# Graph layers, quantised feed-forward, masked attention and a small digit MLP

A Trainium2 kernel in raw Bass, and a series of changes to it. Each change is traced through the code, then its result is given.

The kernel keeps `x` in SBUF as `x_all` and works through `UNITS` units of `UB` = 2 batch entries. A first loop normalises rows on the vector engine, multiplies by the adjacency and the graph weights on the tensor engine, and adds the bias on `pool`. A second loop quantises the rows for the feed-forward, computes masked relations with their norms, and adds the attention; `sp` then stores the outer columns of each unit. Last, `mlp_block` gathers marked rows into slots with `sel`, runs the MLP through the PSUM banks of `MAIN`, `RB` and `LAST`, and sums the digits it finds into `digit`, block 0 always and later blocks under an `If`. There are no automatic dependencies: every order between engines comes from a semaphore count, and the order between dependent instructions of one engine from a semaphore count or a drain, except that matmuls complete in program order.

## The inputs

The reference program's inputs, by name, type and shape:

~~~text
x: float32 [32, 256, 256]
adj: float32 [256, 256]
L0_gnn_weight: float32 [256, 256]
L0_gnn_bias: float32 [256]
L0_ffn_weight: float32 [256, 256]
L1_gnn_Wq: float32 [256, 256]
L1_gnn_Wk: float32 [256, 256]
L1_gnn_Wv: float32 [256, 256]
L1_ffn_W: float32 [7, 160, 160]
L1_ffn_b: float32 [7, 160]
~~~

## The kernel

This version passes the check below. Parts that the changes do not touch are left out, as marked.

~~~python
from contextlib import ExitStack
import concourse.bass as bass
from concourse import mybir
from concourse.alu_op_type import AluOpType as ALU
ACT = mybir.ActivationFunctionType
AX = mybir.AxisListType
F32 = mybir.dt.float32
BF16 = mybir.dt.bfloat16
I32 = mybir.dt.int32
P = 128
EPS = 1e-5
FP8_MAX = 448.0
AMAX_FLOOR = 1e-12
MAGIC_SHIFT = float(1 << 20)
MIN_NORMAL = 2.0 ** -6
EXPONENT_BITS = 0x7F800000
HALF_BIT = 0x00400000
INT_MAGIC = float(1 << 23)
MARK_COL, MUL_COL, OPCODE_COL = 0, 1, 29
NIBBLES_COL, NIBBLES = 64, 4
OUTPUT_COL, OUTPUT_W = 128, 32
NIB = 16
GE_A, GE_B, GE_OP, GE_RESULT = 0, 1, 30, 2
N_POS_USED = 2
def mlp_columns(layers, ge):
    rem, hid = ge - P, layers - 2
    chunks = P // rem
    widths = {"sq": hid * (2 * P + rem), "rm": hid * chunks * P, "in": N_POS_USED * (P + rem),
              "out_m": rem, "out_r": P, "b_main": layers, "b_rem": layers, "b_out": 1}
    at, start = {}, 0
    for name, width in widths.items():
        at[name] = slice(start, start + width)
        start += width
    return at, start
def adj_ffn_kernel(nc, x, adj, adj_turned, gnn_w, gnn_b, ffn_w, wq, wk, wv_turned, mlp, layers, ge, out):
    B, N, D = x.shape
    LAYERS, GE = layers, ge
    NT = N // P
    DT = D // P
    TILES = B * NT
    UB = 2
    UT = UB * NT
    UNITS = B // UB
    UW = UT * D
    BW = NT * D
    REM = GE - P
    CHUNKS = P // REM
    CW = 512
    SLOTS = CW * CHUNKS // N_POS_USED // P
    HALF = SLOTS // 2
    BLOCKS = TILES // SLOTS
    HID = LAYERS - 2
    RELUS = LAYERS - 1
    NF = NIBBLES + 1
    x_rows = x.rearrange("b (h p) d -> p (b h) d", p=P)
    out_rows = out.rearrange("b (h p) d -> p (b h) d", p=P)
    with ExitStack() as ctx:
        def sb(name, shape, dt=F32):
            return ctx.enter_context(nc.sbuf_tensor(name, shape, dt))
        def sem(name):
            return ctx.enter_context(nc.semaphore(name))
# ... lines 62 to 84 left out
        w6_m, w6_r = mlp_sb[:, at["out_m"]], mlp_sb[:, at["out_r"]]
        b_main, b_rem, b_out = mlp_sb[:, at["b_main"]], mlp_sb[:, at["b_rem"]], mlp_sb[:, at["b_out"]]
        iota_slot = sb("iota_slot", [P, TILES])
        iota_down = sb("iota_down", [P, NIBBLES * NIB])
# ... lines 89 to 94 left out
        buf_2 = sb("buf_2", [P, UW])
        buf_3 = sb("buf_3", [P, UW])
        buf_4 = sb("buf_4", [P, UW])
        buf_5 = sb("buf_5", [P, UW])
        q_rows = sb("q_rows", [P, UT, D], BF16)
        q_t = sb("q_t", [P, UB, DT, N], BF16)
# ... lines 101 to 114 left out
        psum = ctx.enter_context(nc.psum_tensor("psum", [P, 8, 512], F32))
        bias_bc = q_rows[:, 0:2, :].rearrange("p t d -> p (t d)").bitcast(F32)
        def tiles(buf):
            return buf[:].rearrange("p (t d) -> p t d", d=D)
        xn_a = [tiles(buf_n), tiles(buf_1)]
        y_t = [b[:].rearrange("p (b e n) -> p b e n", b=UB, e=DT) for b in (buf_2, buf_3)]
        xn_b = tiles(buf_n)
        xn_t = buf_1[:].rearrange("p (e b n) -> p e b n", e=DT, b=UB)
        qk_t = buf_2[:].rearrange("p (e b n) -> p e b n", e=DT, b=UB)
        v_sb = buf_3[:].rearrange("p (b m d) -> p b m d", b=UB, m=NT)
        rel_t = buf_4[:].rearrange("p (b m n) -> p b m n", b=UB, m=NT)
        rel_sq = buf_5[:].rearrange("p (b m n) -> p b m n", b=UB, m=NT)
        hit = wq_sb[:].rearrange("p e d -> p (e d)")[:, 0:UT * NIBBLES * NIB].rearrange("p (t i) -> p t i", t=UT)
        code = wk_sb[:].rearrange("p e d -> p (e d)")[:, 0:TILES * NIBBLES].rearrange("p (t g) -> p t g", g=NIBBLES)
        feats = gnn_w_sb[:].rearrange("p e d -> p (e d)")[:, 0:NF * TILES].rearrange("p (f t) -> p f t", f=NF)
        free = ffn_w_sb[:].rearrange("p e d -> p (e d)")
        mask = free[:, 0:2 * TILES].rearrange("p (a t) -> p a t", a=2)
        pos, slot_of, spread_r = (free[:, i * TILES:(i + 1) * TILES] for i in (2, 3, 4))
        digit = free[:, 5 * TILES:(5 + N_POS_USED) * TILES].rearrange("p (t a) -> p t a", a=N_POS_USED)
        f_rows = buf_w[:].rearrange("p (s f) -> p s f", f=P)
        f_t = buf_m[:].rearrange("p (h c) -> p h c", h=2)
        hid = [buf_1[:, 0:CW], buf_1[:, CW:2 * CW], buf_2[:, 0:CW], buf_2[:, CW:2 * CW]]
        hid_r = [buf_3[:, 0:CW], buf_5[:, 0:CW]]
        last_sb = buf_3[:, CW:2 * CW]
        sel = buf_4[:, 0:SLOTS * TILES].rearrange("p (s t) -> p s t", s=SLOTS)
        prod = buf_4[:, SLOTS * TILES:2 * SLOTS * TILES]
        onehot = xn_all[:, 0:TILES * OUTPUT_W // D, :].rearrange("p a b -> p (a b)")
        def unit(buf, k):
            return buf[:, bass.ds(UT * k, UT), :] if not isinstance(k, int) else buf[:, UT * k:UT * (k + 1), :]
        def half(buf, k, b):
            t = UT * k + NT * b
            return buf[:, bass.ds(t, NT), :] if not isinstance(k, int) else buf[:, t:t + NT, :]
        def column(buf, k):
            return buf[:, bass.ds(k, 1)] if not isinstance(k, int) else buf[:, k:k + 1]
        def after(k, first=0):
            return k >= first if isinstance(k, int) else True
        x_loaded = [sem("x_loaded_even"), sem("x_loaded_odd")]
        adj_loaded, gnn_loaded, ffn_loaded = sem("adj_loaded"), sem("gnn_loaded"), sem("ffn_loaded")
        att_loaded, mlp_loaded = sem("att_loaded"), sem("mlp_loaded")
        consts_ready, zeros_ready = sem("consts_ready"), sem("zeros_ready")
# ... lines 155 to 172 left out
        att_done, x3_added = sem("att_done"), sem("x3_added")
        hits_ready, codes_ready, base_ready = sem("hits_ready"), sem("codes_ready"), sem("base_ready")
        base_left, base_right, output_stored = sem("base_left"), sem("base_right"), sem("output_stored")
        f_zeroed, mask_step, feats_step, slots_step = sem("f_zeroed"), sem("mask_step"), sem("feats_step"), sem("slots_step")
        counted, most_ready, most_int = sem("counted"), sem("most_ready"), sem("most_int")
        selected, product, f_ready = sem("selected"), sem("product"), sem("f_ready")
        f_turned, f_t_ready = sem("f_turned"), sem("f_t_ready")
        main_done = [sem(f"main{c}_done") for c in range(CHUNKS)]
        hid_ready = [sem(f"hid{c}_ready") for c in range(CHUNKS)]
        rem_done, hid_r_ready = sem("rem_done"), sem("hid_r_ready")
        last_done, last_ready, last_turned = sem("last_done"), sem("last_ready"), sem("last_turned")
        clip_step, spread_step, spread_sum = sem("clip_step"), sem("spread_step"), sem("spread_sum")
        digit_zeroed, digit_ready, final_step, final_ready = (
            sem("digit_zeroed"), sem("digit_ready"), sem("final_step"), sem("final_ready"))
        waited = {}
        def stand_alone(engine, name):
            if name not in waited:
                waited[name] = sem(f"waited_{name}")
            engine.sem_inc(waited[name], 1)
        Y, G = (1, 2), (3, 4)
        QT, QK, FFN, VB, REL, XT, ATT, SS = 0, (1, 2), (3, 4), (5, 6), (1, 2), (3, 4), (5, 6), 7
        PREP = 7
        MAIN, RB, LAST, FT = (1, 2, 3, 4), 5, 0, (6, 7)
        block = ctx.enter_context(nc.Block())
        @block.sync
        def _(sp):
            for par in range(2):
                sp.dma_start(unit(x_all, par), unit(x_rows, par)).then_inc(x_loaded[par], 16)
            with sp.Fori(1, UNITS // 2) as j:
                for par in range(2):
                    sp.wait_ge(x_loaded[par], 16 * j)
                    stand_alone(sp, "sp")
                    sp.dma_start(unit(x_all, 2 * j + par), unit(x_rows, 2 * j + par)).then_inc(x_loaded[par], 16)
            def store(k):
                sp.wait_ge(base_ready, k + 1)
                stand_alone(sp, "sp")
                if after(k, 1):
                    sp.wait_ge(base_left, 16 * k)
                    sp.wait_ge(base_right, 16 * k)
                stand_alone(sp, "sp")
                sp.dma_start(unit(out_rows, k)[:, :, 0:OUTPUT_COL],
                             unit(x_all, k)[:, :, 0:OUTPUT_COL]).then_inc(base_left, 16)
                sp.dma_start(unit(out_rows, k)[:, :, OUTPUT_COL + OUTPUT_W:D],
                             unit(x_all, k)[:, :, OUTPUT_COL + OUTPUT_W:D]).then_inc(base_right, 16)
            store(0)
            with sp.Fori(1, UNITS) as k:
                store(k)
            sp.wait_ge(final_ready, 1)
            sp.dma_start(out_rows[:, :, OUTPUT_COL:OUTPUT_COL + OUTPUT_W],
                         x_all[:, :, OUTPUT_COL:OUTPUT_COL + OUTPUT_W]).then_inc(output_stored, 16)
            sp.wait_ge(base_left, 16 * UNITS)
            sp.wait_ge(base_right, 16 * UNITS)
            sp.wait_ge(output_stored, 16)
        @block.gpsimd
        def _(pool):
            pool.memset(ident[:], 0.0).then_inc(zeros_ready, 1)
            pool.wait_ge(zeros_ready, 1)
            pool.affine_select(out=ident[:], in_=ident[:], compare_op=ALU.not_equal, fill=1.0, base=0,
                               pattern=[[-1, P]], channel_multiplier=1).then_inc(ident_ready, 1)
            pool.memset(eps[:], EPS)
            pool.memset(ones[:], 1.0).then_inc(consts_ready, 1)
            pool.wait_ge(ident_ready, 1)
            pool.tensor_copy(ident_bf[:], ident[:]).then_inc(consts_ready, 1)
            pool.iota(iota_slot[:], [[1, TILES]], base=1, channel_multiplier=0, allow_small_or_imprecise_dtypes=True)
            pool.iota(iota_down[:], [[0, NIBBLES], [-1, NIB]], base=NIB, channel_multiplier=0,
                      allow_small_or_imprecise_dtypes=True)
            pool.iota(iota_up[:], [[1, NIB]], base=1, channel_multiplier=0,
                      allow_small_or_imprecise_dtypes=True).then_inc(consts_ready, 1)
            pool.wait_ge(gnn_loaded, 32)
            def add_bias(k):
                pool.wait_ge(ln_rows[0], k + 1)
                pool.tensor_tensor(unit(x_all, k), unit(x_all, k),
                                   bias_bc.unsqueeze(1).to_broadcast([P, UT, D]), ALU.add).then_inc(bias_added, 1)
            with pool.Fori(0, UNITS) as k:
                add_bias(k)
            pool.wait_ge(amax_parts, 2)
            pool.partition_all_reduce(amax[:], amax_p[:], P, bass.bass_isa.ReduceOp.max).then_inc(amax_ready, 1)
            with pool.Fori(0, UNITS) as k:
                pool.wait_ge(ln_rows[3], k + 1)
                pool.tensor_tensor(unit(x_all, k), unit(x_all, k), unit(xn_all, k), ALU.add).then_inc(base_ready, 1)
            pool.memset(buf_w[:], 0.0).then_inc(f_zeroed, 1)
            pool.wait_ge(counted, 1)
            pool.partition_all_reduce(most[:], pos[:, TILES - 1:TILES], P, bass.bass_isa.ReduceOp.max).then_inc(most_ready, 1)
        @block.scalar
        def _(act):
            def load(dst, src, s):
                act.dma_start(dst, src).then_inc(s, 16)
            def rows(w):
                return w.rearrange("(t p) d -> p t d", p=P)
# ... lines 262 to 269 left out
            def root(n, k, src=None):
                act.wait_ge(ln_moments[n], k + 1)
                act.activation(std[:, n], mv[:, n % 2, :, 1], ACT.Sqrt, bias=eps[:, 0:1]).then_inc(ln_std[n], 1)
            act.wait_ge(consts_ready, 1)
            root(0, 0)
            def phase_a(k, par, last=False):
                if not last:
                    root(0, k + 1)
                for b in range(UB):
                    act.wait_ge(y_done, UB * k + b + 1)
                    act.copy(y_t[par][:, b].rearrange("p e n -> p (e n)"), psum[:, Y[b], :]).then_inc(y_moved, 1)
                if after(k, 1):
                    root(1, k - 1)
# ... lines 283 to 292 left out
            def scale_up(k):
                if after(k, 1):
                    act.wait_ge(q_ready, k)
                act.activation(buf_w[:], unit(xn_all, k).rearrange("p t d -> p (t d)"), ACT.Copy,
                               scale=fscale_up[:, 0:1]).then_inc(scaled_ready, 1)
            def move_q(k):
                act.wait_ge(q_turned, k + 1)
                act.copy(q_t[:].rearrange("p b e n -> p (b e n)"), psum[:, QT, :].bitcast(BF16)).then_inc(q_t_ready, 1)
            def move_xt(k):
                for b in range(UB):
                    act.wait_ge(xt_turned, UB * k + b + 1)
                    act.copy(xn_t[:, :, b, :], psum[:, XT[b], :].rearrange("p (e n) -> p e n", e=DT)).then_inc(xt_moved, 1)
            def move_qk(k):
                for e in range(DT):
                    act.wait_ge(qk_done, DT * k + e + 1)
                    act.copy(qk_t[:, e].rearrange("p b n -> p (b n)"), psum[:, QK[e], :]).then_inc(qk_moved, 1)
            def move_v(k, b):
                act.wait_ge(v_done, UB * k + b + 1)
                act.copy(v_sb[:, b].rearrange("p m d -> p (m d)"), psum[:, VB[b], :]).then_inc(v_moved, 1)
            def square_rel(k):
                for b in range(UB):
                    act.wait_ge(rel_masked, UB * k + b + 1)
                    act.activation(rel_sq[:, b], rel_t[:, b], ACT.Square).then_inc(sq_ready, 1)
            def root_norm(k):
                act.wait_ge(ss_done, k + 1)
                act.activation(std[:, 0], psum[:, SS, 0:UT], ACT.Sqrt).then_inc(norm_ready, 1)
# ... lines 319 to 324 left out
            def phase_b(k, final=None):
                nxt = final is None or final < UNITS - 1
                nxt2 = final is None or final < UNITS - 2
                if nxt:
                    move_q(k + 1)
                if after(k, 1):
                    root(3, k - 1)
                move_qk(k)
# ... lines 333 to 345 left out
            phase_b(UNITS - 2, UNITS - 2)
            phase_b(UNITS - 1, UNITS - 1)
            root(3, UNITS - 1)
            act.wait_ge(mlp_loaded, 16)
            def relu(dst, src, bias, s):
                act.activation(dst, src, ACT.Relu, bias=bias).then_inc(s, 1)
            def mlp_block(j):
                for h in range(2):
                    act.wait_ge(f_turned, 2 * j + h + 1)
                    act.copy(f_t[:, h, :], psum[:, FT[h], :]).then_inc(f_t_ready, 1)
                for l in range(RELUS):
                    act.wait_ge(rem_done, RELUS * j + l + 1)
                    relu(hid_r[l % 2], psum[:, RB, :], b_rem[:, l:l + 1], hid_r_ready)
                    for c in range(0, CHUNKS, 2):
                        act.wait_ge(main_done[c], RELUS * j + l + 1)
                        relu(hid[c], psum[:, MAIN[c], :], b_main[:, l:l + 1], hid_ready[c])
                act.wait_ge(last_done, j + 1)
                act.activation(last_sb, psum[:, LAST, :], ACT.Identity, bias=b_out[:, 0:1]).then_inc(last_ready, 1)
            mlp_block(0)
            act.wait_ge(most_int, 1)
            n = act.value_load(most_i[0:1, 0:1])
            with act.Fori(1, BLOCKS) as j:
                with act.If(SLOTS * j < n):
                    mlp_block(j)
        @block.tensor
        def _(pe):
            pe.wait_ge(adj_loaded, 16)
            pe.wait_ge(gnn_loaded, 32)
            def y_part(k, par):
                pe.wait_ge(ln_rows[0], k + 1)
                for b in range(UB):
                    if after(k, 1):
                        pe.wait_ge(y_moved, UB * (k - 1) + b + 1)
                    for e in range(DT):
                        for m in range(NT):
                            mm = pe.matmul(psum[:, Y[b], e * N:(e + 1) * N],
                                           xn_a[par][:, b * NT + m, e * P:(e + 1) * P], adj_t[:, m, :],
                                           start=m == 0, stop=m == NT - 1)
                    mm.then_inc(y_done, 1)
            def gnn_part(k, par):
                for b in range(UB):
                    pe.wait_ge(y_moved, UB * k + b + 1)
                    if after(k, 1):
                        pe.wait_ge(x1_added, UB * (k - 1) + b + 1)
                    for h in range(NT):
                        for e in range(DT):
                            mm = pe.matmul(psum[:, G[b], h * D:(h + 1) * D],
                                           y_t[par][:, b, e, h * P:(h + 1) * P], gnn_w_sb[:, e, :],
                                           start=e == 0, stop=e == DT - 1)
                    mm.then_inc(gnn_done, 1)
# ... lines 396 to 398 left out
            with pe.Fori(1, UNITS // 2) as j:
                for par in range(2):
                    y_part(2 * j + par, par)
                    gnn_part(2 * j + par - 1, 1 - par)
            gnn_part(UNITS - 1, 1)
            pe.wait_ge(att_loaded, 64)
# ... lines 405 to 409 left out
            def turn_q(k):
                pe.wait_ge(q_ready, k + 1)
                if after(k, 1):
                    pe.wait_ge(q_t_ready, k)
                bank = psum[:, QT, :].bitcast(BF16)
                for b in range(UB):
                    for e in range(DT):
                        for m in range(NT):
                            at = ((b * DT + e) * NT + m) * P
                            mm = pe.transpose(bank[:, at:at + P], q_rows[:, b * NT + m, e * P:(e + 1) * P], ident_bf[:])
                mm.then_inc(q_turned, 1)
            def ffn(k):
                pe.wait_ge(q_t_ready, k + 1)
                for b in range(UB):
                    if after(k, 1):
                        pe.wait_ge(xt_moved, UB * (k - 1) + b + 1)
                    for h in range(NT):
                        for e in range(DT):
                            mm = pe.matmul(psum[:, FFN[b], h * D:(h + 1) * D], q_t[:, b, e, h * P:(h + 1) * P],
                                           ffn_wq[:, e, :], start=e == 0, stop=e == DT - 1)
                    mm.then_inc(ffn_done, 1)
            def turn_x(k):
                pe.wait_ge(ln_rows[2], k + 1)
                for b in range(UB):
                    for e in range(DT):
                        for m in range(NT):
                            at = (e * NT + m) * P
                            mm = pe.transpose(psum[:, XT[b], at:at + P], xn_b[:, b * NT + m, e * P:(e + 1) * P], ident[:])
                    mm.then_inc(xt_turned, 1)
            def qk(k):
                pe.wait_ge(xt_moved, UB * (k + 1))
                for o in range(DT):
                    if after(k, 1):
                        pe.wait_ge(rel_masked, UB * (k - 1) + o + 1)
                    for e in range(DT):
                        mm = pe.matmul(psum[:, QK[o], :], qk_w[:, e, o * P:(o + 1) * P],
                                       xn_t[:, e].rearrange("p b n -> p (b n)"), start=e == 0, stop=e == DT - 1)
                    mm.then_inc(qk_done, 1)
            def values(k):
                for b in range(UB):
                    if after(k, 1):
                        pe.wait_ge(x3_added, UB * (k - 1) + b + 1)
                    for m in range(NT):
                        for e in range(DT):
                            mm = pe.matmul(psum[:, VB[b], m * D:(m + 1) * D], xn_t[:, e, b, m * P:(m + 1) * P],
                                           wv_t[:, e, :], start=e == 0, stop=e == DT - 1)
                    mm.then_inc(v_done, 1)
            def relations(k):
                pe.wait_ge(qk_moved, DT * (k + 1))
                for b in range(UB):
                    for m in range(NT):
                        for e in range(DT):
                            mm = pe.matmul(psum[:, REL[b], m * N:(m + 1) * N], xn_t[:, e, b, m * P:(m + 1) * P],
                                           qk_t[:, e, b, :], start=e == 0, stop=e == DT - 1)
                    mm.then_inc(rel_done, 1)
            def attend(k):
                for b in range(UB):
                    pe.wait_ge(rel_masked, UB * k + b + 1)
                    pe.wait_ge(v_moved, UB * k + b + 1)
                    for h in range(NT):
                        for m in range(NT):
                            mm = pe.matmul(psum[:, ATT[b], h * D:(h + 1) * D], rel_t[:, b, m, h * P:(h + 1) * P],
                                           v_sb[:, b, m, :], start=m == 0, stop=m == NT - 1)
                    mm.then_inc(att_done, 1)
            def sum_squares(k):
                pe.wait_ge(sq_ready, UB * (k + 1))
                if after(k, 1):
                    pe.wait_ge(norm_ready, k)
                for b in range(UB):
                    for h in range(NT):
                        for m in range(NT):
                            mm = pe.matmul(psum[:, SS, b * NT + h:b * NT + h + 1], rel_sq[:, b, m, h * P:(h + 1) * P],
                                           ones[:, 0:1], start=m == 0, stop=m == NT - 1)
                mm.then_inc(ss_done, 1)
# ... lines 484 to 490 left out
            turn_x(0)
            def phase_b(k, last=False):
                if not last:
                    turn_q(k + 1)
                qk(k)
                if not last:
                    ffn(k + 1)
                values(k)
                relations(k)
                if not last:
                    turn_x(k + 1)
                attend(k)
                sum_squares(k)
            phase_b(0)
            with pe.Fori(1, UNITS - 1) as k:
                phase_b(k)
            phase_b(UNITS - 1, last=True)
            pe.wait_ge(mlp_loaded, 16)
            def mlp_block(j):
                pe.wait_ge(f_ready, j + 1)
                for h in range(2):
                    for s in range(HALF):
                        mm = pe.transpose(psum[:, FT[h], s * P:(s + 1) * P], f_rows[:, h * HALF + s, :], ident[:])
                    mm.then_inc(f_turned, 1)
                for c in range(CHUNKS):
                    if c % 2 == 0:
                        pe.wait_ge(f_t_ready, 2 * j + c // 2 + 1)
                    pe.matmul(psum[:, MAIN[c], :], w_in_m[:, c % 2, :], f_t[:, c // 2, :],
                              start=True, stop=True).then_inc(main_done[c], 1)
                for c in range(CHUNKS):
                    mm = pe.matmul(psum[REM * c:REM * (c + 1), RB, :], w_in_r[:, c % 2, :], f_t[:, c // 2, :],
                                   start=True, stop=True)
                mm.then_inc(rem_done, 1)
                for l in range(1, HID + 1):
                    done = RELUS * j + l
                    def from_main(c):
                        pe.wait_ge(hid_ready[c], done)
                        pe.matmul(psum[:, MAIN[c], :], w_mm[:, l - 1, :], hid[c], start=True, stop=False)
                    for c in range(CHUNKS - 1):
                        from_main(c)
                    pe.wait_ge(hid_r_ready, done)
                    pe.wait_ge(hid_ready[CHUNKS - 1], done)
                    for c in range(CHUNKS):
                        pe.matmul(psum[REM * c:REM * (c + 1), RB, :], w_mr[:, l - 1, :], hid[c],
                                  start=True, stop=False, skip_group_check=True)
                    pe.matmul(psum[:, RB, :], w_rr[:, l - 1, :], hid_r[(l - 1) % 2], start=False, stop=True,
                              skip_group_check=True).then_inc(rem_done, 1)
                    from_main(CHUNKS - 1)
                    for c in range(CHUNKS):
                        pe.matmul(psum[:, MAIN[c], :], w_rm[:, l - 1, c, :], hid_r[(l - 1) % 2],
                                  start=False, stop=True).then_inc(main_done[c], 1)
                for c in range(CHUNKS):
                    pe.wait_ge(hid_ready[c], RELUS * (j + 1))
                    pe.matmul(psum[REM * c:REM * (c + 1), LAST, :], w6_m[:], hid[c],
                              start=True, stop=False, skip_group_check=True)
                pe.wait_ge(hid_r_ready, RELUS * (j + 1))
                pe.matmul(psum[:, LAST, :], w6_r[:], hid_r[HID % 2], start=False, stop=True,
                          skip_group_check=True).then_inc(last_done, 1)
                pe.wait_ge(last_ready, j + 1)
                for s in range(HALF):
                    mm = pe.transpose(psum[:, FT[0], s * P:(s + 1) * P], last_sb[:, s * P:(s + 1) * P], ident[:])
                mm.then_inc(last_turned, 1)
            mlp_block(0)
            pe.wait_ge(most_int, 1)
            n = pe.value_load(most_i[0:1, 0:1])
            with pe.Fori(1, BLOCKS) as j:
                with pe.If(SLOTS * j < n):
                    mlp_block(j)
        @block.vector
        def _(dve):
            def moments(n, k):
                stand_alone(dve, "dve")
                for i in range(UT):
                    ins = dve.bn_stats(stats[:, n % 2, i], tile_of(x_all, k, i))
                ins.then_inc(ln_stats[n], 1)
                dve.wait_ge(ln_stats[n], k + 1)
                stand_alone(dve, "dve")
                for i in range(UT):
                    ins = dve.bn_aggr(mv[:, n % 2, i], stats[:, n % 2, i])
                ins.then_inc(ln_moments[n], 1)
            def tile_of(buf, k, i):
                return buf[:, UT * k + i, :]
            def normalise(n, k, dst):
                dve.wait_ge(ln_std[n], k + 1)
                dve.reciprocal(rstd[:, n], std[:, n]).then_inc(ln_rstd[n], 1)
                dve.wait_ge(ln_rstd[n], k + 1)
                for i in range(UT):
                    ins = dve.tensor_scalar(dst(i), tile_of(x_all, k, i), mv[:, n % 2, i, 0:1], rstd[:, n, i:i + 1],
                                            ALU.subtract, ALU.mult)
                ins.then_inc(ln_rows[n], 1)
            dve.wait_ge(ffn_loaded, 16)
            dve.tensor_reduce(amax_p[:, 1:2], ffn_w_sb[:].rearrange("p e d -> p (e d)"), AX.X, ALU.max,
                              apply_absolute_value=True).then_inc(amax_parts, 1)
            def first_norm(k, par, j):
                dve.wait_ge(x_loaded[par], 16 * (j + 1))
                moments(0, k)
            def first_rows(k, par):
                if after(k, 2):
                    dve.wait_ge(y_done, UB * (k - 1))
                normalise(0, k, lambda i: xn_a[par][:, i, :])
            def add_gnn(k):
                dve.wait_ge(bias_added, k + 1)
                for b in range(UB):
                    dve.wait_ge(gnn_done, UB * k + b + 1)
                    dve.tensor_tensor(half(x_all, k, b), psum[:, G[b], :].rearrange("p (h d) -> p h d", h=NT),
                                      half(x_all, k, b), ALU.add).then_inc(x1_added, 1)
                dve.wait_ge(x1_added, UB * (k + 1))
            def see_amax(k):
                dve.wait_ge(ln_rows[1], k + 1)
                dve.tensor_reduce(column(amax_u, k), unit(xn_all, k).rearrange("p t d -> p (t d)"), AX.X, ALU.max,
                                  apply_absolute_value=True).then_inc(amax_seen, 1)
            def phase_a(k, par, j, nxt=True):
                if nxt:
                    first_norm(k + 1, 1 - par, j + par)
                if after(k, 2):
                    see_amax(k - 2)
                if nxt:
                    first_rows(k + 1, 1 - par)
                if after(k, 1):
                    add_gnn(k - 1)
                    moments(1, k - 1)
                    normalise(1, k - 1, lambda i: tile_of(xn_all, k - 1, i))
# ... lines 613 to 616 left out
            with dve.Fori(1, UNITS // 2 - 1) as j:
                for par in range(2):
                    phase_a(2 * j + par, par, j)
            phase_a(UNITS - 2, 0, UNITS // 2 - 1)
# ... lines 621 to 623 left out
            dve.wait_ge(amax_seen, UNITS)
            dve.tensor_reduce(amax_p[:, 0:1], amax_u[:], AX.X, ALU.max).then_inc(amax_parts, 1)
            dve.wait_ge(amax_ready, 1)
            dve.wait_ge(consts_ready, 3)
# ... lines 628 to 637 left out
            def exponents(m, w):
                return dve.tensor_scalar(m.bitcast(I32), w.bitcast(I32), EXPONENT_BITS, HALF_BIT,
                                         ALU.bitwise_and, ALU.bitwise_or)
            def at_least(m):
                return dve.tensor_scalar(m, m, 1.5 * MIN_NORMAL * MAGIC_SHIFT, None, ALU.max)
            def quantise(k):
# ... lines 644 to 649 left out
                dve.scalar_tensor_tensor(out=buf_t[:], in0=src, scalar=fscale[:, 0:1], in1=buf_m[:],
                                         op0=ALU.mult, op1=ALU.add).then_inc(summed_ready, 1)
                dve.wait_ge(summed_ready, k + 1)
                if after(k, 1):
# ... lines 654 to 665 left out
            dve.scalar_tensor_tensor(out=wc, in0=w_flat, scalar=fscale[:, 1:2], in1=wb,
                                     op0=ALU.mult, op1=ALU.add).then_inc(wq_step, 1)
            dve.wait_ge(wq_step, 4)
            dve.tensor_tensor(ffn_wq[:].rearrange("p e d -> p (e d)"), wc, wb, ALU.subtract).then_inc(ffn_wq_ready, 1)
            def add_ffn(k):
                for b in range(UB):
                    dve.wait_ge(ffn_done, UB * k + b + 1)
                    dve.scalar_tensor_tensor(out=half(x_all, k, b), in0=psum[:, FFN[b], :].rearrange("p (h d) -> p h d", h=NT),
                                             scalar=fout[:, 0:1], in1=half(x_all, k, b),
                                             op0=ALU.mult, op1=ALU.add).then_inc(x2_added, 1)
                dve.wait_ge(x2_added, UB * (k + 1))
            def mask_relations(k):
                for b in range(UB):
                    dve.wait_ge(rel_done, UB * k + b + 1)
                    dve.tensor_tensor(rel_t[:, b], psum[:, REL[b], :].rearrange("p (m n) -> p m n", m=NT), adj_nat[:],
                                      ALU.mult).then_inc(rel_masked, 1)
            def add_att(k):
# ... lines 683 to 685 left out
                for b in range(UB):
                    dve.wait_ge(att_done, UB * k + b + 1)
                    for h in range(NT):
                        i = b * NT + h
                        ins = dve.scalar_tensor_tensor(
                            out=tile_of(x_all, k, i), in0=psum[:, ATT[b], h * D:(h + 1) * D],
                            scalar=rstd[:, 0, i:i + 1], in1=tile_of(x_all, k, i), op0=ALU.mult, op1=ALU.add)
                    ins.then_inc(x3_added, 1)
                dve.wait_ge(x3_added, UB * (k + 1))
            def nibbles(k):
                dve.wait_ge(ln_rows[3], k + 1)
                dve.scalar_tensor_tensor(
                    out=hit, in0=unit(xn_all, k)[:, :, NIBBLES_COL:NIBBLES_COL + NIBBLES * NIB], scalar=0.5,
                    in1=iota_down[:].unsqueeze(1).to_broadcast([P, UT, NIBBLES * NIB]),
                    op0=ALU.is_gt, op1=ALU.mult).then_inc(hits_ready, 1)
                dve.wait_ge(hits_ready, k + 1)
                dve.tensor_reduce(unit(code, k), hit.rearrange("p t (g i) -> p t g i", g=NIBBLES),
                                  AX.X, ALU.max).then_inc(codes_ready, 1)
            def finish(k):
                add_att(k)
                moments(3, k)
            def fourth_rows(k):
                normalise(3, k, lambda i: tile_of(xn_all, k, i))
# ... lines 709 to 713 left out
            def phase_b(k, final=None):
# ... lines 715 to 718 left out
                if nxt:
                    add_ffn(k + 1)
                    moments(2, k + 1)
                if after(k, 1):
                    fourth_rows(k - 1)
                if nxt:
                    normalise(2, k + 1, lambda i: xn_b[:, i, :])
                if after(k, 1):
                    nibbles(k - 1)
                mask_relations(k)
# ... lines 729 to 738 left out
            def xn_col(c):
                return xn_all[:, :, c]
# ... lines 741 to 744 left out
            dve.wait_ge(mask_step, 2)
            dve.tensor_tensor_scan(pos, ones[:], mask[:, 1], 0.0, ALU.mult, ALU.add).then_inc(counted, 1)
            dve.wait_ge(counted, 1)
            dve.tensor_tensor(slot_of, pos, mask[:, 1], ALU.mult).then_inc(slots_step, 1)
            dve.wait_ge(codes_ready, UNITS)
            by_tile = feats[:, 0:NIBBLES, :].rearrange("p f t -> p t f")
            dve.tensor_scalar(by_tile, code, -1.0, float(NIB), ALU.mult, ALU.add).then_inc(feats_step, 1)
            dve.wait_ge(feats_step, 1)
            dve.scalar_tensor_tensor(out=by_tile, in0=code, scalar=0.0, in1=by_tile,
# ... lines 754 to 758 left out
            dve.wait_ge(slots_step, 1)
            dve.wait_ge(feats_step, 3)
            dve.wait_ge(f_zeroed, 1)
            dve.wait_ge(mlp_loaded, 16)
            def mlp_block(j):
                if after(j, 1):
                    dve.wait_ge(f_turned, 2 * j)
                slots = iota_slot[:, bass.ds(SLOTS * j, SLOTS)] if not isinstance(j, int) else iota_slot[:, 0:SLOTS]
                dve.tensor_tensor(sel, slot_of.unsqueeze(1).to_broadcast([P, SLOTS, TILES]),
                                  slots.unsqueeze(2).to_broadcast([P, SLOTS, TILES]), ALU.is_equal).then_inc(selected, 1)
                dve.wait_ge(selected, j + 1)
                prod_s = prod.rearrange("p (s t) -> p s t", s=SLOTS)
                for f in range(NF):
                    if after(j, 1) or f:
                        dve.wait_ge(product, 2 * (NF * j + f))
                    dve.tensor_tensor(prod_s, sel, feats[:, f, :].unsqueeze(1).to_broadcast([P, SLOTS, TILES]),
                                      ALU.mult).then_inc(product, 1)
                    dve.wait_ge(product, 2 * (NF * j + f) + 1)
                    ins = dve.tensor_reduce(f_rows[:, :, f:f + 1], prod_s, AX.X, ALU.add)
                    ins.then_inc(product, 1)
                dve.wait_ge(product, 2 * NF * (j + 1))
                dve.tensor_copy(f_rows[:, 0:1, NF:NF + 1], f_rows[:, 0:1, NF:NF + 1]).then_inc(f_ready, 1)
                for l in range(RELUS):
                    for c in range(1, CHUNKS, 2):
                        dve.wait_ge(main_done[c], RELUS * j + l + 1)
                        dve.tensor_scalar(hid[c], psum[:, MAIN[c], :], b_main[:, l:l + 1], 0.0,
                                          ALU.add, ALU.max).then_inc(hid_ready[c], 1)
                dve.wait_ge(last_turned, j + 1)
                got = psum[:, FT[0], :].rearrange("p (s c r) -> p s c r", c=CHUNKS, r=REM)[:, :, :, 0]
                into = found[:].rearrange("p a (h s) -> p s h a", h=2)
                for a in range(N_POS_USED):
                    ins = dve.tensor_scalar(into[:, :, :, a], got[:, :, a:CHUNKS:N_POS_USED], 0.0, float(NIB - 1), ALU.max, ALU.min)
                ins.then_inc(clip_step, 1)
                dve.wait_ge(clip_step, 3 * j + 1)
                dve.tensor_scalar(found[:], found[:], INT_MAGIC, INT_MAGIC, ALU.add, ALU.subtract).then_inc(clip_step, 1)
                dve.wait_ge(clip_step, 3 * j + 2)
                dve.tensor_scalar(found[:], found[:], 1.0, None, ALU.add).then_inc(clip_step, 1)
                dve.wait_ge(clip_step, 3 * j + 3)
                prod_t = prod.rearrange("p (t s) -> p t s", s=SLOTS)
                for a in range(N_POS_USED):
                    if after(j, 1) or a:
                        dve.wait_ge(spread_sum, N_POS_USED * j + a)
                    else:
                        dve.wait_ge(digit_zeroed, 1)
                    dve.tensor_tensor(prod_t, sel.rearrange("p s t -> p t s"),
                                      found[:, a, :].unsqueeze(1).to_broadcast([P, TILES, SLOTS]),
                                      ALU.mult).then_inc(spread_step, 1)
                    dve.wait_ge(spread_step, 2 * (N_POS_USED * j + a) + 1)
                    dve.tensor_reduce(spread_r.unsqueeze(2), prod_t, AX.X, ALU.add).then_inc(spread_step, 1)
                    dve.wait_ge(spread_step, 2 * (N_POS_USED * j + a) + 2)
                    dve.tensor_tensor(digit[:, :, a], digit[:, :, a], spread_r, ALU.add).then_inc(spread_sum, 1)
            mlp_block(0)
            dve.wait_ge(most_int, 1)
            n = dve.value_load(most_i[0:1, 0:1])
            with dve.Fori(1, BLOCKS) as j:
                with dve.If(SLOTS * j < n):
                    mlp_block(j)
            ins = dve.engine_nop()
            dve.drain().then_inc(digit_ready, 1)
            dve.wait_ge(digit_ready, 1)
            dve.wait_ge(base_ready, UNITS)
            dve.tensor_tensor(onehot.rearrange("p (t a i) -> p t a i", t=TILES, a=N_POS_USED),
                              digit.unsqueeze(3).to_broadcast([P, TILES, N_POS_USED, NIB]),
                              iota_up[:].unsqueeze(1).unsqueeze(1).to_broadcast([P, TILES, N_POS_USED, NIB]),
                              ALU.is_equal).then_inc(final_step, 1)
            dve.wait_ge(final_step, 1)
            cols = x_all[:, :, OUTPUT_COL:OUTPUT_COL + OUTPUT_W]
            dve.scalar_tensor_tensor(out=cols, in0=onehot.rearrange("p (t c) -> p t c", t=TILES), scalar=2.0, in1=cols,
                                     op0=ALU.mult, op1=ALU.add).then_inc(final_ready, 1)
def lay_out_mlp(w, b):
    import numpy as np
# ... lines 830 to 839 left out
    for c in range(chunks):
# ... lines 841 to 843 left out
        laid[quadrant, at["out_r"].start + rem * c] = w[-1, GE_RESULT, P:]
        laid[quadrant, at["b_rem"]] = b[:, P:].T
    laid[:, at["sq"]] = sq.reshape(P, -1)
    laid[:, at["rm"]] = rm.reshape(P, -1)
# ... lines 848 to 857 left out
def kernel(x, adj, L0_gnn_weight, L0_gnn_bias, L0_ffn_weight, L1_gnn_Wq, L1_gnn_Wk, L1_gnn_Wv, L1_ffn_W, L1_ffn_b):
# ... lines 859 to 870 left out
    args = [nc.dram_tensor(name, a.shape, mybir.dt.from_np(a.dtype), kind="ExternalInput").ap()
            for name, a in laid.items()]
    out = nc.dram_tensor("out", x.shape, F32, kind="ExternalOutput").ap()
# ... lines 874 to 876 left out
~~~

## The check

Each version is built for the chip and then run in the instruction-level simulator with its race detector on. The run must end, and the outputs must be finite and agree with the reference within bounds. A version can fail by a data race (a PSUM bank conflict among them), a semaphore race, a deadlock, NaN or inf, wrong values, a read of memory that it has not written, or a refusal by the build. The simulator fills memory that was never written with NaN and refuses most reads of bytes that still belong to an earlier tile.

## Change 1, to the kernel above

~~~diff
--- before.py
+++ after.py
@@ -205,7 +205,6 @@
                     sp.dma_start(unit(x_all, 2 * j + par), unit(x_rows, 2 * j + par)).then_inc(x_loaded[par], 16)
             def store(k):
                 sp.wait_ge(base_ready, k + 1)
-                stand_alone(sp, "sp")
                 if after(k, 1):
                     sp.wait_ge(base_left, 16 * k)
                     sp.wait_ge(base_right, 16 * k)
@@ -768,16 +767,17 @@
                                   slots.unsqueeze(2).to_broadcast([P, SLOTS, TILES]), ALU.is_equal).then_inc(selected, 1)
                 dve.wait_ge(selected, j + 1)
                 prod_s = prod.rearrange("p (s t) -> p s t", s=SLOTS)
+                steps = 2 * NF - 1
                 for f in range(NF):
-                    if after(j, 1) or f:
-                        dve.wait_ge(product, 2 * (NF * j + f))
+                    if f:
+                        dve.wait_ge(product, steps * j + 2 * f)
+                    elif after(j, 1):
+                        dve.wait_ge(f_ready, j)
                     dve.tensor_tensor(prod_s, sel, feats[:, f, :].unsqueeze(1).to_broadcast([P, SLOTS, TILES]),
                                       ALU.mult).then_inc(product, 1)
-                    dve.wait_ge(product, 2 * (NF * j + f) + 1)
-                    ins = dve.tensor_reduce(f_rows[:, :, f:f + 1], prod_s, AX.X, ALU.add)
-                    ins.then_inc(product, 1)
-                dve.wait_ge(product, 2 * NF * (j + 1))
-                dve.tensor_copy(f_rows[:, 0:1, NF:NF + 1], f_rows[:, 0:1, NF:NF + 1]).then_inc(f_ready, 1)
+                    dve.wait_ge(product, steps * j + 2 * f + 1)
+                    dve.tensor_reduce(f_rows[:, :, f:f + 1], prod_s, AX.X,
+                                      ALU.add).then_inc(product if f < NF - 1 else f_ready, 1)
                 for l in range(RELUS):
                     for c in range(1, CHUNKS, 2):
                         dve.wait_ge(main_done[c], RELUS * j + l + 1)
@@ -813,7 +813,6 @@
             with dve.Fori(1, BLOCKS) as j:
                 with dve.If(SLOTS * j < n):
                     mlp_block(j)
-            ins = dve.engine_nop()
             dve.drain().then_inc(digit_ready, 1)
             dve.wait_ge(digit_ready, 1)
             dve.wait_ge(base_ready, UNITS)
~~~

The change drops one `stand_alone` in `store` and the `engine_nop` before the drain, removes the `tensor_copy` in the vector `mlp_block`, and lets the last `tensor_reduce` increment `f_ready`. Two things are to be checked: whether every `product` wait matches `2 * NF - 1` increments per block, and whether `f_ready` rises only once all `NF` columns of `f_rows` are written and the earlier reads of `prod` are ordered.

`NF` is `NIBBLES + 1`, 5, so `steps` is 9. A block puts five multiplications and four `tensor_reduce` instructions on `product`, because the reduce with `f` = 4 goes to `f_ready`. The multiplication of column `f` brings 9j + 2f + 1, the count its reduce waits for. Up to `f` = 3 that reduce brings 9j + 2f + 2, the count column `f + 1` waits for. A block ends at 9j + 9, and the next starts from there.

The last reduce is issued after the wait for 9j + 9, so columns 0 to 3 have completed, and its own completion raises `f_ready` to j + 1: five columns written. In a later block column 0 waits for `f_ready` at j. The write of `prod_t` follows `last_turned`, which the tensor engine raises after its own `pe.wait_ge(f_ready, j + 1)`; the reads of `prod_t` are waited for on `spread_step`.

The removed `tensor_copy` copied column 5 of slot 0 onto itself. The Trainium skill (PSUM — Partial Sum Buffer) says that a drain waits until the engine is idle, so `digit_ready` covers `digit` without the nop. `store` keeps its three waits; the dropped call incremented a semaphore that no printed line waits for.

Verdict: it passes the check.

Result: the version passed the check.

## Change 2, to the kernel above

This one passes the check and is taken as given; a later change starts from it.

~~~diff
--- before.py
+++ after.py
@@ -559,12 +559,12 @@
         @block.vector
         def _(dve):
             def moments(n, k):
-                stand_alone(dve, "dve")
+                stand_alone(dve, ffn_loaded)
                 for i in range(UT):
                     ins = dve.bn_stats(stats[:, n % 2, i], tile_of(x_all, k, i))
                 ins.then_inc(ln_stats[n], 1)
                 dve.wait_ge(ln_stats[n], k + 1)
-                stand_alone(dve, "dve")
+                stand_alone(dve, ffn_loaded)
                 for i in range(UT):
                     ins = dve.bn_aggr(mv[:, n % 2, i], stats[:, n % 2, i])
                 ins.then_inc(ln_moments[n], 1)
~~~

## Change 3, on top of change 2

~~~diff
--- before.py
+++ after.py
@@ -134,7 +134,7 @@
         f_rows = buf_w[:].rearrange("p (s f) -> p s f", f=P)
         f_t = buf_m[:].rearrange("p (h c) -> p h c", h=2)
         hid = [buf_1[:, 0:CW], buf_1[:, CW:2 * CW], buf_2[:, 0:CW], buf_2[:, CW:2 * CW]]
-        hid_r = [buf_3[:, 0:CW], buf_5[:, 0:CW]]
+        hid_r = buf_3[:, 0:CW]
         last_sb = buf_3[:, CW:2 * CW]
         sel = buf_4[:, 0:SLOTS * TILES].rearrange("p (s t) -> p s t", s=SLOTS)
         prod = buf_4[:, SLOTS * TILES:2 * SLOTS * TILES]
@@ -184,11 +184,8 @@
         clip_step, spread_step, spread_sum = sem("clip_step"), sem("spread_step"), sem("spread_sum")
         digit_zeroed, digit_ready, final_step, final_ready = (
             sem("digit_zeroed"), sem("digit_ready"), sem("final_step"), sem("final_ready"))
-        waited = {}
-        def stand_alone(engine, name):
-            if name not in waited:
-                waited[name] = sem(f"waited_{name}")
-            engine.sem_inc(waited[name], 1)
+        def stand_alone(engine, met):
+            engine.wait_ge(met, 1)
         Y, G = (1, 2), (3, 4)
         QT, QK, FFN, VB, REL, XT, ATT, SS = 0, (1, 2), (3, 4), (5, 6), (1, 2), (3, 4), (5, 6), 7
         PREP = 7
@@ -201,15 +198,14 @@
             with sp.Fori(1, UNITS // 2) as j:
                 for par in range(2):
                     sp.wait_ge(x_loaded[par], 16 * j)
-                    stand_alone(sp, "sp")
+                    stand_alone(sp, x_loaded[par])
                     sp.dma_start(unit(x_all, 2 * j + par), unit(x_rows, 2 * j + par)).then_inc(x_loaded[par], 16)
             def store(k):
                 sp.wait_ge(base_ready, k + 1)
-                stand_alone(sp, "sp")
                 if after(k, 1):
                     sp.wait_ge(base_left, 16 * k)
                     sp.wait_ge(base_right, 16 * k)
-                stand_alone(sp, "sp")
+                stand_alone(sp, base_ready)
                 sp.dma_start(unit(out_rows, k)[:, :, 0:OUTPUT_COL],
                              unit(x_all, k)[:, :, 0:OUTPUT_COL]).then_inc(base_left, 16)
                 sp.dma_start(unit(out_rows, k)[:, :, OUTPUT_COL + OUTPUT_W:D],
@@ -355,7 +351,7 @@
                     act.copy(f_t[:, h, :], psum[:, FT[h], :]).then_inc(f_t_ready, 1)
                 for l in range(RELUS):
                     act.wait_ge(rem_done, RELUS * j + l + 1)
-                    relu(hid_r[l % 2], psum[:, RB, :], b_rem[:, l:l + 1], hid_r_ready)
+                    relu(hid_r, psum[:, RB, :], b_rem[:, l:l + 1], hid_r_ready)
                     for c in range(0, CHUNKS, 2):
                         act.wait_ge(main_done[c], RELUS * j + l + 1)
                         relu(hid[c], psum[:, MAIN[c], :], b_main[:, l:l + 1], hid_ready[c])
@@ -533,18 +529,18 @@
                     for c in range(CHUNKS):
                         pe.matmul(psum[REM * c:REM * (c + 1), RB, :], w_mr[:, l - 1, :], hid[c],
                                   start=True, stop=False, skip_group_check=True)
-                    pe.matmul(psum[:, RB, :], w_rr[:, l - 1, :], hid_r[(l - 1) % 2], start=False, stop=True,
+                    pe.matmul(psum[:, RB, :], w_rr[:, l - 1, :], hid_r, start=False, stop=True,
                               skip_group_check=True).then_inc(rem_done, 1)
                     from_main(CHUNKS - 1)
                     for c in range(CHUNKS):
-                        pe.matmul(psum[:, MAIN[c], :], w_rm[:, l - 1, c, :], hid_r[(l - 1) % 2],
+                        pe.matmul(psum[:, MAIN[c], :], w_rm[:, l - 1, c, :], hid_r,
                                   start=False, stop=True).then_inc(main_done[c], 1)
                 for c in range(CHUNKS):
                     pe.wait_ge(hid_ready[c], RELUS * (j + 1))
                     pe.matmul(psum[REM * c:REM * (c + 1), LAST, :], w6_m[:], hid[c],
                               start=True, stop=False, skip_group_check=True)
                 pe.wait_ge(hid_r_ready, RELUS * (j + 1))
-                pe.matmul(psum[:, LAST, :], w6_r[:], hid_r[HID % 2], start=False, stop=True,
+                pe.matmul(psum[:, LAST, :], w6_r[:], hid_r, start=False, stop=True,
                           skip_group_check=True).then_inc(last_done, 1)
                 pe.wait_ge(last_ready, j + 1)
                 for s in range(HALF):
~~~

The change turns `stand_alone` into a wait for a semaphore to reach 1, drops one call in `store`, and keeps `hid_r` in one buffer instead of two. Two things are to be checked: whether each semaphore given to `stand_alone` has reached 1 by an earlier wait, and whether every matmul reading `hid_r` for one layer finishes before `relu` writes the next layer there.

`sp` calls `stand_alone(sp, x_loaded[par])` after waiting for 16 * j with j from 1, and `stand_alone(sp, base_ready)` after waiting for k + 1. On `dve`, `dve.wait_ge(ffn_loaded, 16)` stands ahead of the printed calls that reach `moments`. Each `engine.wait_ge(met, 1)` therefore meets a count of at least 1, and none blocks.

For `hid_r`, take block 0. The `w_in_r` matmuls bring `rem_done` to 1, and `relu` of layer 0 fills `buf_3[:, 0:CW]`. With `l` = 1 the tensor engine issues the `w_rr` matmul, which brings `rem_done` to 2, then `from_main(CHUNKS - 1)`, then one `w_rm` matmul per bank of `MAIN`. All of the `w_rm` matmuls read `hid_r`.

The scalar engine, at `l` = 1, waits for `rem_done` at 2 and writes `hid_r`; its `main_done` waits so far asked for 1, and those for 2 come after this write. The Trainium skill (TensorE: Matmul & The Clock Gate) has matmuls complete in program order, so 2 covers everything through `w_rr` and no `w_rm` matmul. Layer 1 can overwrite `buf_3` while layer 0's values are still to be read: a data race.

Verdict: it fails with a data race.

Result: the version failed with a data race.

~~~text
RaceCondition: Single-core race (core 0)
WRITE(buf_3) without proper synchronization with prior op READ(buf_3) which is PE instruction #1249, but this WRITE is only synchronized with PE instructions through #1244.
Prior Instruction I-980 :  PE Matmult out=[dt.float32@psum_set+2048:[[4096, 128], [1, 512]]] in=[dt.float32@buf_3_set:[[1024, 128], [1, 512]], dt.float32@mlp_sb_set+1824:[[4495, 128], [1, 128]]] start_tensor_calc=False stop_tensor_calc=True tile_size=(128, 128) tile_position=(0, 0)  update:S[main3_done]++1
Current Instruction I-441 : ACT Activation wait:S[rem_done]>=2 out=[dt.float32@buf_3_set:[[1024, 128], [1, 512]]] in=[dt.float32@psum_set+2560:[[4096, 128], [1, 512]], dt.float32@mlp_sb_set+4488:[[4495, 128], [1, 1]], 1, 0] func=ActivationFunctionType.Relu  update:S[hid_r_ready]++1
~~~

## Change 4, to the kernel above

~~~diff
--- before.py
+++ after.py
@@ -134,7 +134,7 @@
         f_rows = buf_w[:].rearrange("p (s f) -> p s f", f=P)
         f_t = buf_m[:].rearrange("p (h c) -> p h c", h=2)
         hid = [buf_1[:, 0:CW], buf_1[:, CW:2 * CW], buf_2[:, 0:CW], buf_2[:, CW:2 * CW]]
-        hid_r = [buf_3[:, 0:CW], buf_5[:, 0:CW]]
+        hid_r = buf_3[:, 0:CW]
         last_sb = buf_3[:, CW:2 * CW]
         sel = buf_4[:, 0:SLOTS * TILES].rearrange("p (s t) -> p s t", s=SLOTS)
         prod = buf_4[:, SLOTS * TILES:2 * SLOTS * TILES]
@@ -355,7 +355,7 @@
                     act.copy(f_t[:, h, :], psum[:, FT[h], :]).then_inc(f_t_ready, 1)
                 for l in range(RELUS):
                     act.wait_ge(rem_done, RELUS * j + l + 1)
-                    relu(hid_r[l % 2], psum[:, RB, :], b_rem[:, l:l + 1], hid_r_ready)
+                    relu(hid_r, psum[:, RB, :], b_rem[:, l:l + 1], hid_r_ready)
                     for c in range(0, CHUNKS, 2):
                         act.wait_ge(main_done[c], RELUS * j + l + 1)
                         relu(hid[c], psum[:, MAIN[c], :], b_main[:, l:l + 1], hid_ready[c])
@@ -533,18 +533,18 @@
                     for c in range(CHUNKS):
                         pe.matmul(psum[REM * c:REM * (c + 1), RB, :], w_mr[:, l - 1, :], hid[c],
                                   start=True, stop=False, skip_group_check=True)
-                    pe.matmul(psum[:, RB, :], w_rr[:, l - 1, :], hid_r[(l - 1) % 2], start=False, stop=True,
+                    pe.matmul(psum[:, RB, :], w_rr[:, l - 1, :], hid_r, start=False, stop=True,
                               skip_group_check=True).then_inc(rem_done, 1)
                     from_main(CHUNKS - 1)
                     for c in range(CHUNKS):
-                        pe.matmul(psum[:, MAIN[c], :], w_rm[:, l - 1, c, :], hid_r[(l - 1) % 2],
+                        pe.matmul(psum[:, MAIN[c], :], w_rm[:, l - 1, c, :], hid_r,
                                   start=False, stop=True).then_inc(main_done[c], 1)
                 for c in range(CHUNKS):
                     pe.wait_ge(hid_ready[c], RELUS * (j + 1))
                     pe.matmul(psum[REM * c:REM * (c + 1), LAST, :], w6_m[:], hid[c],
                               start=True, stop=False, skip_group_check=True)
                 pe.wait_ge(hid_r_ready, RELUS * (j + 1))
-                pe.matmul(psum[:, LAST, :], w6_r[:], hid_r[HID % 2], start=False, stop=True,
+                pe.matmul(psum[:, LAST, :], w6_r[:], hid_r, start=False, stop=True,
                           skip_group_check=True).then_inc(last_done, 1)
                 pe.wait_ge(last_ready, j + 1)
                 for s in range(HALF):
~~~

The change replaces the two alternating `hid_r` buffers, in `buf_3` and `buf_5`, with the one in `buf_3`, for the writer and all readers. Two things are to be checked: whether the `rem_done` wait before `relu` covers every matmul that reads the previous layer's `hid_r`, the `w_rm` ones included, and whether the final `w6_r` matmul finishes before the next block's first `relu` writes `hid_r`.

In block 0 the `w_in_r` matmuls bring `rem_done` to 1, and `relu` of layer 0 fills `hid_r`. At `l` = 1 the tensor engine issues the `w_mr` matmuls and then the `w_rr` matmul, whose increment makes `rem_done` 2. Behind it come `from_main(CHUNKS - 1)` and one `w_rm` matmul per bank of `MAIN`, each reading `hid_r` and raising `main_done[c]`.

At `l` = 1 `act.wait_ge(rem_done, RELUS * j + l + 1)` passes at 2, and `relu` writes `buf_3[:, 0:CW]`. The scalar engine's earlier `main_done` waits asked for 1; those for 2 stand after this write. By the Trainium skill (TensorE: Matmul & The Clock Gate) matmuls complete in program order, so 2 covers `w_rr` and what precedes it, and no `w_rm` matmul. Those reads can meet layer 1's values in place of layer 0's.

The `w6_r` matmul raises `last_done`, and the scalar engine waits for j + 1 there before it writes `last_sb` and goes on to another block. That place holds. The write for layer 1 still races with the `w_rm` reads of `buf_3`.

Verdict: it fails with a data race.

Result: the version failed with a data race.

~~~text
RaceCondition: Single-core race (core 0)
WRITE(buf_3) without proper synchronization with prior op READ(buf_3) which is PE instruction #1249, but this WRITE is only synchronized with PE instructions through #1244.
Prior Instruction I-982 :  PE Matmult out=[dt.float32@psum_set+2048:[[4096, 128], [1, 512]]] in=[dt.float32@buf_3_set:[[1024, 128], [1, 512]], dt.float32@mlp_sb_set+1824:[[4495, 128], [1, 128]]] start_tensor_calc=False stop_tensor_calc=True tile_size=(128, 128) tile_position=(0, 0)  update:S[main3_done]++1
Current Instruction I-443 : ACT Activation wait:S[rem_done]>=2 out=[dt.float32@buf_3_set:[[1024, 128], [1, 512]]] in=[dt.float32@psum_set+2560:[[4096, 128], [1, 512]], dt.float32@mlp_sb_set+4488:[[4495, 128], [1, 1]], 1, 0] func=ActivationFunctionType.Relu  update:S[hid_r_ready]++1
~~~
